# A change to a kernel

A Trainium2 kernel in raw Bass. Each change is traced through the code before it is run; then its result is given, and at the end why.

## The inputs

From the reference program:

~~~python
kernel_name = 'mk_vit_tower_cls_d1_tok_img1024_r4_1972a4'
~~~

The reference program's inputs, by name, type and shape:

~~~text
x: float32 [32, 64, 256, 4]
cls_tok: float32 [1, 1, 256]
L0_tok_Wq_w: float32 [64, 64]
L0_tok_Wq_b: float32 [64]
L0_tok_Wk_w: float32 [64, 64]
L0_tok_Wk_b: float32 [64]
L0_tok_Wv_w: float32 [64, 64]
L0_tok_Wv_b: float32 [64]
L0_tok_w_bias: float32 [256, 256]
L0_tok_out_w: float32 [256, 256]
L0_tok_out_b: float32 [256]
L0_tok_ln_g: float32 [256]
L0_tok_ln_b: float32 [256]
L0_tok_local_mask: bool [256, 256]
L0_attn_Wq: float32 [256, 256]
L0_attn_Wkv: float32 [256, 1280]
L0_attn_Wout: float32 [1024, 256]
L0_ffn_g1: float32 [256]
L0_ffn_Wq: float32 [256, 256]
L0_ffn_Wdkv: float32 [256, 128]
L0_ffn_Wuk: float32 [128, 256]
L0_ffn_Wuv: float32 [128, 256]
L0_ffn_Wo: float32 [256, 256]
L0_ffn_g2: float32 [256]
L0_ffn_gate_w: float32 [256, 8]
L0_ffn_w1: float32 [8, 256, 512]
L0_ffn_w2: float32 [8, 512, 256]
~~~

## The kernel

This version passes the check below. Parts that the changes do not touch are left out, as marked.

~~~python
from contextlib import ExitStack
import numpy as np
import concourse.bass as bass
from concourse import mybir
class Names:
    pass
F32 = mybir.dt.float32
F32R = mybir.dt.float32r
BF16 = mybir.dt.bfloat16
U8 = mybir.dt.uint8
I32 = mybir.dt.int32
U32 = mybir.dt.uint32
# ... lines 13 to 15 left out
P = 128
F, L, H = 64, 256, 4
MODEL = F * H
KT = MODEL // P
LT = L // P
SEQ = L + 1
# ... lines 22 to 26 left out
NEXP, HID = 8, 512
MT = HID // P
TOKT, TOKW = 5, 128
CHUNK = 66 * P
ROW = MODEL + 2
# ... lines 32 to 37 left out
def sbuf(nc, ctx, name, shape, dt=F32):
    return ctx.enter_context(nc.sbuf_tensor(name, shape, dt))
# ... lines 40 to 42 left out
def sems(nc, ctx, *names):
    held = [nc.alloc_semaphore(n) for n in names]
    ctx.callback(release, nc, held)
    return held
# ... lines 47 to 51 left out
def load_constants(nc, v, a):
    with ExitStack() as ctx:
# ... lines 54 to 80 left out
        ps = ctx.enter_context(nc.psum_tensor("ps0", [P, 8, 512], F32))
        (zeroed, tables, ld_bd, ld_w, ld_mask, ld_bias, ld_cls, ld_vcls, st_vcls, mask_f, wb_ready, wbT, bias_split,
         cls_stats, cls_norm, cls_T, cls_Tc, cls_proj, cls_sq, cls_ss, cls_rn, cls_unit, ld_qk, cls_mul, cls_sum,
         cls_pair, cls_step, cls_v, identr, cls_lift, cls_rstd, powers) = sems(
# ... lines 85 to 88 left out
        block = ctx.enter_context(nc.Block())
        @block.sync
        def _(sp):
# ... lines 92 to 108 left out
            for hh in range(2):
                rows = slice(hh * F, (hh + 1) * F)
                sp.dma_start(v.wkv_bd[rows, hh * F:(hh + 1) * F], a.wkT).then_inc(ld_bd, 16)
                sp.dma_start(v.wkv_bd[rows, P + hh * F:P + (hh + 1) * F], a.wvT).then_inc(ld_bd, 16)
                sp.dma_start(v.wq_bd[rows, hh * F:(hh + 1) * F], a.wqT).then_inc(ld_bd, 16)
# ... lines 114 to 136 left out
        def _(pool):
# ... lines 138 to 203 left out
        def _(act):
            act.wait_ge(wbT, 1)
            for s in range(LT):
                act.activation(v.ewT[:, s, :], ps[:, s, 0:L], ACT.Exp)
            act.wait_ge(cls_proj, 1)
            act.activation(sq[:, 0:512], ps[0:1, 3, :], ACT.Square).then_inc(cls_sq, 1)
            act.activation(sq[:, 512:1536], ps[0:1, 4:6, :].rearrange("p a n -> p (a n)"),
                           ACT.Square).then_inc(cls_sq, 1)
        @block.vector
        def _(dve):
# ... lines 214 to 218 left out
            dve.tensor_scalar(rstd[:, 1:2], mv[:, 1:2], LN_EPS, None, ALU.add).then_inc(cls_stats, 1)
# ... lines 220 to 250 left out
            dve.tensor_reduce(ss[:, 0:32], sq[:, 0:512].rearrange("p (g d) -> p g d", d=DK), AX.X,
                              ALU.add).then_inc(cls_ss, 1)
            dve.tensor_reduce(ss[:, 32:48], sq[:, 512:1536].rearrange("p (g d) -> p g d", d=DV), AX.X,
                              ALU.add).then_inc(cls_ss, 1)
# ... lines 255 to 271 left out
            dve.tensor_reduce(sums[:], qkw[:].rearrange("p w (h d) -> p w h d", d=DK), AX.X, ALU.add).then_inc(cls_sum, 1)
# ... lines 273 to 289 left out
            dve.tensor_reduce(pcr[:], pcm[:], AX.X, ALU.add).then_inc(cls_step, 1)
# ... lines 291 to 298 left out
        def _(pe):
            pe.wait_ge(tables, 1)
            pe.wait_ge(wb_ready, 1)
            for s in range(LT):
                for t in range(LT):
                    last = pe.transpose(ps[:, s, t * P:(t + 1) * P], wb[:, t, s * P:(s + 1) * P], v.ident[:])
            last.then_inc(wbT, 1)
            pe.wait_ge(cls_norm, 1)
            for k in range(KT):
                last = pe.transpose(ps[:, 2, k:k + 1], cn[:, k * P:(k + 1) * P], v.ident[0:1, 0:1])
            last.then_inc(cls_T, 1)
            pe.wait_ge(cls_Tc, 1)
            for k in range(KT):
                pe.matmul(ps[0:1, 3, :], cnT[:, k:k + 1], v.wqk[:, k, :], start=k == 0, stop=k == KT - 1)
            for n in range(2):
                for k in range(KT):
                    last = pe.matmul(ps[0:1, 4 + n, :], cnT[:, k:k + 1], v.wv[:, k, n * 512:(n + 1) * 512],
                                     start=k == 0, stop=k == KT - 1)
            last.then_inc(cls_proj, 1)
def mixer_and_attention(nc, v, a, nb):
    with ExitStack() as ctx:
# ... lines 320 to 373 left out
        ps = ctx.enter_context(nc.psum_tensor("psA", [P, 8, 512], F32))
        (x_loaded, x2_ready, q_done, kv_done, eq_done, ek_done, ev_done, den_done, den_t, den_r, num_done, y_done,
         hpre_done, ln_stats, ln_rooted, ln_done, h1_done, ln2_stats, ln2_rooted, xn_done, xn_T, xT_done) = sems(
# ... lines 377 to 379 left out
        (kT_done, kT_copied, k_sq, cls_done, prl_done, racl_done, k_lift, k_inv, v_done, v_sq, v_ss, v_lift, v_rn, v_c,
         v_ready, p_sq, p_hi, p_ready, acl_done, qT_done, qT_copied, q_sq, qn_done, q_lift, q_inv) = sems(
# ... lines 382 to 384 left out
        (sim_done, relu_done, prob_done, av_done, o_copied, o_sq, o_ss, ss_done, cleared) = sems(
            nc, ctx, "sim_done", "relu_done", "prob_done", "av_done", "o_copied", "o_sq", "o_ss", "ss_done", "cleared")
        (o_low, o_lift, o_rooted, o_norms, o_tanh, o_scale, sc_turned, sc_hi, sc_split, sc_spread, oT_done, out_done,
         h2_done, h2_stored, h1_kept, pool_step) = sems(
            nc, ctx, "o_low", "o_lift", "o_rooted", "o_norms", "o_tanh", "o_scale", "sc_turned", "sc_hi", "sc_split",
            "sc_spread", "oT_done", "out_done", "h2_done", "h2_stored", "h1_kept", "pool_step")
        block = ctx.enter_context(nc.Block())
# ... lines 392 to 394 left out
        VPIECES = ((0, 0, 4), (0, 1, 7), (1, 0, 5), (1, 1, 4))
# ... lines 396 to 407 left out
        def _(sp):
            def load_x(j):
                src = x_flat[bass.ds(j, 1)].rearrange("n c m -> c (n m)")
                sp.dma_start(xraw[0:F, 4:4 + L * H], src).then_inc(x_loaded, 16)
                sp.dma_start(xraw[F:P, 3:3 + L * H], src).then_inc(x_loaded, 16)
            def store(i):
                sp.wait_ge(h2_done, i + 1)
                sp.dma_start(a.hs[bass.ds(i, 1)].rearrange("n p m -> p (n m)"), h2[:]).then_inc(h2_stored, 16)
            load_x(0)
            sp.wait_ge(x2_ready, 1)
            load_x(1)
            with sp.Fori(2, nb) as j:
                at, done = sp.snap(j), sp.snap(j - 2)
                sp.wait_ge(x2_ready, j)
                load_x(at)
                store(done)
            store(nb - 2)
            store(nb - 1)
            sp.wait_ge(h2_stored, 16 * nb + 1)
        @block.gpsimd
        def _(pool):
# ... lines 429 to 433 left out
            def keep_h1(i, d):
                need(pool, h2_done, i)
                pool.wait_ge(h1_done, LT * i + LT)
                pool.sem_inc(pool_step, 1)
                pool.tensor_copy(h1k[:], h1[:, d]).then_inc(h1_kept, 1)
            def class_parts(j, e):
# ... lines 440 to 443 left out
                pool.sem_inc(pool_step, 1)
# ... lines 445 to 483 left out
        def _(act):
# ... lines 485 to 584 left out
        def _(dve):
            def layer_norm_stats(j, src, st, mvt, rs, sem):
# ... lines 587 to 593 left out
                dve.tensor_scalar(rs[:, 0], mvt[:, :, 1], LN_EPS, None, ALU.add).then_inc(sem, 1)
# ... lines 595 to 604 left out
            def denominators(j):
                dve.wait_ge(den_done, j + 1)
                dve.wait_ge(eq_done, j + 1)
                dve.scalar_tensor_tensor(den[:], eq[:], 1.0, ps[:, BDEN, :].rearrange("p (a n) -> p a n", a=2),
                                         ALU.add, ALU.mult).then_inc(den_t, 1)
                dve.wait_ge(den_t, j + 1)
                dve.reciprocal(rden[:], den[:]).then_inc(den_r, 1)
            def mixed_rows(j):
                dve.wait_ge(den_r, j + 1)
                dve.wait_ge(num_done, j + 1)
                dve.tensor_tensor(yT[:], ps[:, BNUM, :].rearrange("p (a n) -> p a n", a=2), rden[:],
                                  ALU.mult).then_inc(y_done, 1)
# ... lines 617 to 623 left out
            def first_norm(j, e):
# ... lines 625 to 627 left out
                for t in range(LT):
                    dve.scalar_tensor_tensor(h1[:, e, t], ln[:, t], rstd[:, 1, t:t + 1], v.b_ln[:], ALU.mult,
                                             ALU.add).then_inc(h1_done, 1)
# ... lines 631 to 644 left out
            def value_sums(j, n):
                t, half, _ = VPIECES[n]
                dve.wait_ge(v_sq, 4 * j + n + 1)
                dve.tensor_reduce(vss[:, t, 8 * half:8 * half + 8], vsq[:, n % 2].rearrange("p (g d) -> p g d", d=DV),
                                  AX.X, ALU.add).then_inc(v_ss, 1)
# ... lines 650 to 702 left out
            def result(i):
# ... lines 704 to 706 left out
                dve.tensor_tensor(h2[:], ps[:, BOUT, :], h1k[:].rearrange("p t n -> p (t n)"), ALU.add).then_inc(h2_done, 1)
# ... lines 708 to 792 left out
            dve.sem_inc(h2_stored, 1)
# ... lines 794 to 799 left out
        def _(pe):
# ... lines 801 to 837 left out
            def mixer_output(j):
                pe.wait_ge(y_done, j + 1)
# ... lines 840 to 897 left out
            def sim(i, d, p):
# ... lines 899 to 903 left out
                for t in range(LT):
                    for hh in range(2):
                        rows = slice(32 * (2 * g + hh), 32 * (2 * g + hh) + 32)
# ... lines 907 to 1050 left out
def class_tokens(nc, v, a, nb):
    NP = PAIRS * nb
    NT = NP // P
    with ExitStack() as ctx:
# ... lines 1055 to 1062 left out
        on = sbuf(nc, ctx, "b_on", [P, PAIRS, nb])
# ... lines 1064 to 1075 left out
        base = sbuf(nc, ctx, "b_base", [nb, MODEL])
        ps = ctx.enter_context(nc.psum_tensor("psB", [P, 8, 512], F32))
        (squared, norms_sum, norms, tanhed, scaled, unit, attn_out, h2_done, stat, y_done, ysq_done, rms, hn_done,
         hn_T, hT_done, c_done, cT_done, kv_done, v_copied, k_copied, vT_done, v_turned, spread, sc_turned,
         o_done, x_done, stored, lifted, rooted) = sems(
# ... lines 1081 to 1085 left out
        block = ctx.enter_context(nc.Block())
        oc = v.oclsT[:].rearrange("p a b -> p (a b)")
        @block.sync
        def _(sp):
            sp.wait_ge(v_copied, 1)
            sp.dma_start(a.vcls_mla[0:nb], vrow[:]).then_inc(stored, 16)
            sp.wait_ge(x_done, 2)
            rows = a.xs[0:nb * SEQ].rearrange("(n s) d -> n s d", s=SEQ)[:, 0, :]
            sp.dma_start(rows, x[:]).then_inc(stored, 16)
            rows = a.bs[0:nb * SEQ].rearrange("(n s) d -> n s d", s=SEQ)[:, 0, :]
            sp.dma_start(rows, base[:]).then_inc(stored, 16)
            sp.wait_ge(stored, 48)
        @block.gpsimd
        def _(pool):
            pool.wait_ge(lifted, 2)
            power(pool, nrm[:], ssum[:], v.root).then_inc(norms, 1)
            power(pool, rnm[:], ssm[:], v.inv_root).then_inc(norms, 1)
            pool.wait_ge(stat, 3)
            power(pool, rstd[:, 0:1], rstd[:, 4:5], v.inv_root).then_inc(rooted, 1)
            pool.wait_ge(rms, 2)
            power(pool, rstd[:, 3:4], rstd[:, 2:3], v.inv_root).then_inc(rooted, 1)
        @block.scalar
        def _(act):
            act.activation(sq[:], oc, ACT.Square).then_inc(squared, 1)
            act.wait_ge(norms, 1)
            act.activation(th[:], nrm[:], ACT.Tanh).then_inc(tanhed, 1)
            act.wait_ge(y_done, 1)
            act.activation(ysq[:], y[:], ACT.Square).then_inc(ysq_done, 1)
        @block.vector
        def _(dve):
# ... lines 1116 to 1126 left out
            dve.tensor_tensor(h2c[:], ps[0:nb, 1, 0:MODEL], v.cls32[0:nb, :], ALU.add).then_inc(h2_done, 1)
# ... lines 1128 to 1132 left out
            dve.tensor_scalar(rstd[:, 4:5], mv[:, 1:2], LN_EPS, None, ALU.add).then_inc(stat, 1)
            dve.wait_ge(rooted, 1)
            dve.tensor_scalar(y[:], h2c[:], mv[:, 0:1], rstd[:, 0:1], ALU.subtract, ALU.mult).then_inc(y_done, 1)
            dve.wait_ge(ysq_done, 1)
            dve.tensor_reduce(rstd[:, 1:2], ysq[:], AX.X, ALU.add).then_inc(rms, 1)
            dve.wait_ge(rms, 1)
            dve.tensor_scalar(rstd[:, 2:3], rstd[:, 1:2], 1.0 / MODEL, RMS_EPS, ALU.mult, ALU.add).then_inc(rms, 1)
# ... lines 1140 to 1148 left out
            dve.tensor_scalar(v.kclsT[:], ps[:, 6, 0:GROUPS * nb].rearrange("p (g n) -> p g n", g=GROUPS), v.onerow[:, 0:1],
                              None, ALU.add).then_inc(k_copied, 1)
# ... lines 1151 to 1157 left out
            dve.tensor_tensor(x[:], ps[0:nb, 7, 0:MODEL], y[:], ALU.add).then_inc(x_done, 1)
            dve.wait_ge(x_done, 1)
            dve.tensor_tensor(base[:], x[:], h2c[:], ALU.add).then_inc(x_done, 1)
        @block.tensor
        def _(pe):
# ... lines 1163 to 1197 left out
def latent_attention(nc, v, a, nb):
    with ExitStack() as ctx:
# ... lines 1200 to 1224 left out
        on = sbuf(nc, ctx, "m_on", [P, LT, MODEL])
        oT = sbuf(nc, ctx, "m_oT", [P, KT, L])
        x = sbuf(nc, ctx, "m_x", [P, LT, MODEL])
        base = sbuf(nc, ctx, "m_base", [P, LT, MODEL])
# ... lines 1229 to 1231 left out
        ps = ctx.enter_context(nc.psum_tensor("psC", [P, 8, 512], F32))
        (pad_done, preset, h2_loaded, vc_loaded, stored, ln_stats, rooted, y_done, kept, hn_done, hn_T, hT_done, lat_done,
         cT_done, k_done, k_copied, v_done, v_copied, q_done, q_copied, kcls_done, pool_step) = sems(
# ... lines 1235 to 1237 left out
        (s_done, max_done, nm_done, qx_done, t_done, c_done, exp_done, pc_done, pv_done, o_copied, back_done, rec_done,
         on_done, on_turned, oT_done, wo_done, x_done, base_done) = sems(
# ... lines 1240 to 1242 left out
        block = ctx.enter_context(nc.Block())
# ... lines 1244 to 1258 left out
        def _(sp):
            def load_h2(j, d, loaded):
                need(sp, h2_loaded, loaded)
                sp.dma_start(h2[:, d].rearrange("p t n -> p (t n)"),
                             a.hs[bass.ds(j, 1)].rearrange("n p m -> p (n m)")).then_inc(h2_loaded, 16)
# ... lines 1264 to 1268 left out
            def results(i, done):
                sp.wait_ge(x_done, done)
                sp.dma_start(xs_rows[bass.ds(i, 1)].rearrange("n (t p) d -> p (n t) d", p=P), x[:]).then_inc(stored, 16)
                sp.wait_ge(base_done, done)
                sp.dma_start(bs_rows[bass.ds(i, 1)].rearrange("n (t p) d -> p (n t) d", p=P),
                             base[:]).then_inc(stored, 16)
# ... lines 1275 to 1290 left out
            sp.dma_start(a.xs[nb * SEQ:nb * SEQ + pad].rearrange("(p r) d -> p (r d)", p=zparts), zrow[:]).then_inc(stored, 16)
            sp.dma_start(a.bs[nb * SEQ:nb * SEQ + pad].rearrange("(p r) d -> p (r d)", p=zparts), zrow[:]).then_inc(stored, 16)
# ... lines 1293 to 1299 left out
            sp.wait_ge(stored, 32 * nb + 32)
        @block.gpsimd
        def _(pool):
            def roots(j):
                pool.wait_ge(ln_stats, 8 * j + 8)
                power(pool, scale[:], below[:], v.inv_root).then_inc(rooted, 1)
            def keep(j, d):
                need(pool, base_done, j - 1)
                pool.wait_ge(y_done, LT * j + LT)
                pool.sem_inc(pool_step, 1)
                pool.tensor_tensor(hyk[:, d], h2[:, d], y[:], ALU.add).then_inc(kept, 1)
                pool.tensor_copy(yk[:, d], y[:]).then_inc(kept, 1)
            def sample(i, d, before, behind):
                if behind == 2:
                    roots(i + 2)
                if behind:
                    keep(i + 1, 1 - d)
            pool.memset(vc[:], 0.0).then_inc(preset, 1)
            pool.memset(V[:], 0.0).then_inc(preset, 1)
            pool.wait_ge(preset, 2)
            pool.affine_select(out=vc[:], in_=vc[:], compare_op=ALU.not_equal, fill=1.0, base=-DK,
                               pattern=[[0, 2], [0, GROUPS], [1, P]], channel_multiplier=-32).then_inc(preset, 1)
            pool.memset(V[:, :, :, :, DK:DK + 1], 1.0).then_inc(preset, 1)
            pool.memset(nm[:], 0.0).then_inc(preset, 1)
            pool.memset(zrow[:], 0.0).then_inc(pad_done, 1)
            roots(0)
            keep(0, 0)
            roots(1)
            samples(pool, sample, lambda i, d: None)
        @block.scalar
        def _(act):
# ... lines 1331 to 1401 left out
        def _(dve):
            def norm_stats(j, d):
# ... lines 1404 to 1411 left out
                dve.tensor_scalar(below[:, 0], mv[:, :, 1], LN_EPS, None, ALU.add).then_inc(ln_stats, 1)
# ... lines 1413 to 1417 left out
                dve.tensor_scalar(below[:, 1], share[:], RMS_EPS, None, ALU.add).then_inc(ln_stats, 1)
            def normalise(j, d):
                dve.wait_ge(rooted, j + 1)
                need(dve, kept, 2 * j)
                for t in range(LT):
                    dve.tensor_scalar(y[:, t], h2[:, d, t], mv[:, t, 0:1], scale[:, 0, t:t + 1], ALU.subtract,
                                      ALU.mult).then_inc(y_done, 1)
                need(dve, hn_T, j)
                dve.wait_ge(y_done, LT * j + LT)
# ... lines 1427 to 1429 left out
            def class_keys(j, d):
                dve.tensor_copy(kT[:, d, :, 0], v.kclsT[:, :, bass.ds(j, 1)].rearrange("p a b -> p (a b)")).then_inc(kcls_done, 1)
                dve.tensor_copy(kb[:, d], v.kblk[:, bass.ds(j, 1)].rearrange("p a g h -> p (a g) h")).then_inc(kcls_done, 1)
# ... lines 1433 to 1438 left out
            def lower_queries(i, d, g):
                dve.wait_ge(nm_done, 4 * i + g + 1)
                dve.tensor_tensor(qx[:, g % 2], ps[:, OB + g % 2, L:2 * L], qT[:, d, g], ALU.add).then_inc(qx_done, 1)
# ... lines 1442 to 1450 left out
            def result(i, d):
                dve.wait_ge(wo_done, i + 1)
                dve.wait_ge(stored, 32 * i + 32)
                dve.wait_ge(kept, 2 * i + 2)
                out = ps[:, BB, :].rearrange("p (t n) -> p t n", t=LT)
                dve.tensor_tensor(x[:], out, yk[:, d], ALU.add).then_inc(x_done, 1)
                dve.tensor_tensor(base[:], out, hyk[:, d], ALU.add).then_inc(base_done, 1)
# ... lines 1458 to 1492 left out
        def _(pe):
# ... lines 1494 to 1532 left out
            def scores(i, d, g):
# ... lines 1534 to 1544 left out
                for t in (1, 0):
                    cols, keys_t = (slice(0, SEQ), SEQ) if t else (slice(SEQ, SEQ + 1 + P), 1 + P)
                    for h in range(4):
                        rows = slice(32 * h, 32 * h + 32)
# ... lines 1549 to 1563 left out
            def lowered_scores(i, d, g):
                pe.wait_ge(qx_done, 4 * i + g + 1)
                for t in range(LT):
                    for h in range(4):
                        rows = slice(32 * h, 32 * h + 32)
# ... lines 1569 to 1679 left out
def load_experts(nc, v, a):
    with ExitStack() as ctx:
        NST = 4
        stage = sbuf(nc, ctx, "w_stage", [P, NST, KT * HID])
        w_loaded = sems(nc, ctx, *[f"w_loaded{n}" for n in range(NST)])
        hi_done, lo_done, g_loaded, misc = sems(nc, ctx, "w_hi", "w_lo", "g_loaded", "d_misc")
        block = ctx.enter_context(nc.Block())
        parts = [(v.w1h, v.w1l, e) for e in range(NEXP)] + [(v.w2h, v.w2l, e) for e in range(NEXP)]
        @block.sync
        def _(sp):
            sp.dma_start(v.g2[:], a.g2.partition_broadcast(P)).then_inc(g_loaded, 16)
            sp.dma_start(v.gate[:], a.gate_w.rearrange("(k p) e -> p k e", p=P)).then_inc(g_loaded, 16)
            for n, (h, _, e) in enumerate(parts):
                if n >= NST:
                    sp.wait_ge(lo_done, n - NST + 1)
                if h is v.w1h:
                    src = a.w1[e].rearrange("(k p) n -> p k n", p=P)
                    dst = stage[:, n % NST].rearrange("p (k n) -> p k n", k=KT)
                else:
                    src = a.w2[e].rearrange("(m p) d -> p m d", p=P)
                    dst = stage[:, n % NST].rearrange("p (m d) -> p m d", m=MT)
                sp.dma_start(dst, src).then_inc(w_loaded[n % NST], 16)
            sp.wait_ge(g_loaded, 32)
        @block.scalar
        def _(act):
            for n, (h, _, e) in enumerate(parts):
                act.wait_ge(w_loaded[n % NST], 16 * (n // NST + 1))
                act.activation(h[:, e], stage[:, n % NST], ACT.Copy).then_inc(hi_done, 1)
        @block.gpsimd
        def _(pool):
            pool.memset(v.inv_root_d[:], -0.5)
            pool.memset(v.zeros[:], 0.0).then_inc(misc, 1)
            pool.iota(v.token_no[:], pattern=[[P, v.groups * TOKT + 1]], base=0, channel_multiplier=1).then_inc(misc, 1)
            pool.memset(v.ones_d[:], 1.0)
            for e in range(NEXP):
                pool.memset(v.region[:, e:e + 1], float(e * v.rows_e))
            pool.iota(v.tile_no[:], pattern=[[1, v.tile_no.shape[1]]], base=0, channel_multiplier=0)
            pool.memset(v.lower[:], 1.0).then_inc(misc, 1)
            pool.memset(v.before[:], 1.0).then_inc(misc, 1)
# ... lines 1719 to 1727 stand in the diff
                               pattern=[[1, NEXP], [-1, NEXP]], channel_multiplier=0)
            pool.affine_select(out=v.before[:], in_=v.before[:], compare_op=ALU.is_gt, fill=0.0, base=0,
                               pattern=[[1, P]], channel_multiplier=-1)
            pool.affine_select(out=v.identd[:], in_=v.identd[:], compare_op=ALU.not_equal, fill=1.0, base=0,
                               pattern=[[-1, P]], channel_multiplier=1)
        @block.vector
        def _(dve):
            for n, (h, l, e) in enumerate(parts):
                dve.wait_ge(hi_done, n + 1)
                dve.tensor_tensor(l[:, e], stage[:, n % NST], h[:, e].bitcast(F32), ALU.subtract).then_inc(lo_done, 1)
def route(nc, v, a, groups):
    with ExitStack() as ctx:
# ... lines 1740 to 1742 left out
        tn = sbuf(nc, ctx, "d_tn", [P, 2, 2, TOKT, ROW])
# ... lines 1744 to 1752 left out
        second = sbuf(nc, ctx, "d_second", [P, TOKT, NEXP])
# ... lines 1754 to 1759 left out
        idx = sbuf(nc, ctx, "d_idx", [P, 2, 2, TOKT], U32)
        ps = ctx.enter_context(nc.psum_tensor("psR", [P, 8, 512], F32))
        x_loaded = sems(nc, ctx, "r_x0", "r_x1")
        (x_sq, rms, rooted, tn_done, t_T, tT_done, lg_done, lg_copied, ranked, chosen, eb_done, ex_done, counted,
         placed, slots, gates, step, idle_clear, rows_out) = sems(
            nc, ctx, "r_x_sq", "r_rms", "r_rooted", "r_tn", "r_t_T", "r_tT", "r_lg", "r_lg_copied", "r_ranked",
            "r_chosen", "r_eb", "r_ex", "r_counted", "r_placed", "r_slots", "r_gates", "r_step", "r_idle", "r_rows")
        block = ctx.enter_context(nc.Block())
        xs = a.xs[0:groups * TOKT * P].rearrange("(c t p) d -> c p t d", t=TOKT, p=P)
        @block.sync
        def _(sp):
            for n in range(v.idle_rows // P):
                r = NEXP * v.rows_e + n * P
                sp.dma_start(v.xg[r:r + P], v.zeros[:]).then_inc(idle_clear, 16)
            for g in range(groups):
                if g >= 2:
                    sp.wait_ge(tn_done, 2 * TOKT * (g - 1))
                    sp.wait_ge(x_sq, TOKT * (g - 1))
                sp.dma_start(x[:, g % 2], xs[g]).then_inc(x_loaded[g % 2], 16)
            sp.wait_ge(idle_clear, 16 * (v.idle_rows // P))
        @block.gpsimd
        def _(pool):
            def root(g):
                pool.wait_ge(rms, g + 1)
                power(pool, ms[:, g % 2, 2], ms[:, g % 2, 1], v.inv_root_d).then_inc(rooted, 1)
            root(0)
            root(1)
            for g in range(groups):
                pool.wait_ge(slots, g + 1)
                for t in range(TOKT):
                    for s in range(2):
                        sent = 2 * (TOKT * g + t) + s
                        if sent:
                            pool.wait_ge(rows_out, 16 * sent)
                        pool.indirect_dma_start(
                            v.xg, bass.IndirectOffsetOnAxis(ap=idx[:, g % 2, s, t:t + 1], axis=0),
                            tn[:, g % 2, s, t], None).then_inc(rows_out, 16)
                if g + 2 < groups:
                    root(g + 2)
            pool.wait_ge(rows_out, 32 * TOKT * groups)
        @block.scalar
        def _(act):
            def squares(g):
                act.wait_ge(x_loaded[g % 2], 16 * (g // 2 + 1))
                if g:
                    act.wait_ge(x_sq, TOKT * g)
                for t in range(TOKT):
                    act.activation(xsq[:, t], x[:, g % 2, t], ACT.Square,
                                   accum_out=ms[:, g % 2, 0, t:t + 1]).then_inc(x_sq, 1)
            squares(0)
            squares(1)
            for g in range(groups):
                act.wait_ge(t_T, g + 1)
                for n in range(3):
                    cols = min(512, TOKT * MODEL - 512 * n)
                    b = 3 * (g % 2) + n
                    act.activation(tT[:, b, 0:cols], ps[:, b, 0:cols], ACT.Copy).then_inc(tT_done, 1)
                act.wait_ge(lg_done, g + 1)
                if g >= 2:
                    act.wait_ge(ranked, g - 1)
                act.activation(lg[:, g % 2], ps[:, 6, 0:TOKT * NEXP].rearrange("p (t e) -> p t e", t=TOKT),
                               ACT.Copy).then_inc(lg_copied, 1)
                act.wait_ge(eb_done, g + 1)
                act.activation(ex[:, g % 2], eb[:, g % 2], ACT.Exp).then_inc(ex_done, 1)
                if g + 2 < groups:
                    act.wait_ge(rooted, g + 1)
                    squares(g + 2)
        @block.vector
        def _(dve):
            def mean_square(g):
                dve.wait_ge(x_sq, TOKT * g + TOKT)
                dve.tensor_scalar(ms[:, g % 2, 1], ms[:, g % 2, 0], 1.0 / MODEL, RMS_EPS, ALU.mult,
                                  ALU.add).then_inc(rms, 1)
            def rms_norm(g):
                dve.wait_ge(rooted, g + 1)
                if g >= 2:
                    dve.wait_ge(t_T, g - 1)
                    dve.wait_ge(rows_out, 32 * TOKT * (g - 1))
                for t in range(TOKT):
                    for s in range(2):
# ... lines 1840 to 1846 stand in the diff
            rms_norm(0)
            mean_square(1)
            for g in range(groups):
                s = STEPS * g
                dve.wait_ge(lg_copied, g + 1)
                one_e = lg[:, g % 2].unsqueeze(3).to_broadcast([P, TOKT, NEXP, NEXP])
                other = lg[:, g % 2].unsqueeze(2).to_broadcast([P, TOKT, NEXP, NEXP])
# ... lines 1854 to 1863 left out
                dve.tensor_tensor(gt[:], gt[:], eqm[:], ALU.add).then_inc(step, 1)
                dve.wait_ge(step, s + 5)
                dve.tensor_reduce(rank[:], gt[:], AX.X, ALU.add).then_inc(step, 1)
# ... lines 1867 to 1872 left out
                dve.tensor_tensor(second[:], exs[:], sab[:, 1], ALU.mult).then_inc(step, 1)
                dve.wait_ge(step, s + 9)
                dve.tensor_reduce(eb[:, g % 2], second[:], AX.X, ALU.add).then_inc(eb_done, 1)
                if g + 1 < groups:
# ... lines 1877 to 1879 left out
                dve.tensor_tensor(pos[:], ps[:, 7, 0:TOKT * NEXP].rearrange("p (t e) -> p t e", t=TOKT),
                                  v.fill[:, g % 2].unsqueeze(1).to_broadcast([P, TOKT, NEXP]),
                                  ALU.add).then_inc(step, 1)
                dve.tensor_tensor(v.fill[:, (g + 1) % 2], ps[:, 7, TOKT * NEXP:(TOKT + 1) * NEXP], v.fill[:, g % 2],
                                  ALU.add).then_inc(placed, 1)
# ... lines 1885 to 1888 left out
                dve.tensor_reduce(slot[:], posab[:], AX.X, ALU.add).then_inc(step, 1)
# ... lines 1890 to 1892 left out
                dve.tensor_scalar(es[:], ex[:, g % 2], 1.0, None, ALU.add).then_inc(step, 1)
                dve.wait_ge(step, s + 13)
                dve.reciprocal(tn[:, g % 2, 0, :, MODEL], es[:]).then_inc(gates, 1)
                dve.wait_ge(gates, 2 * g + 2)
                dve.tensor_tensor(tn[:, g % 2, 1, :, MODEL], ex[:, g % 2], tn[:, g % 2, 0, :, MODEL],
                                  ALU.mult).then_inc(slots, 1)
                if g + 2 < groups:
                    mean_square(g + 2)
        @block.tensor
        def _(pe):
            def turn(g):
# ... lines 1904 to 1906 left out
                for t in range(TOKT):
                    for k in range(KT):
                        c = (t % 2) * MODEL + k * P
                        last = pe.transpose(ps[:, 3 * (g % 2) + t // 2, c:c + P], tn[:, g % 2, 0, t, k * P:(k + 1) * P],
# ... lines 1911 to 1936 left out
def plan(nc, v):
    with ExitStack() as ctx:
        n_tab = v.tile_no.shape[1]
# ... lines 1940 to 1952 left out
        step, tails, cleared = sems(nc, ctx, "p_step", "p_tails", "p_cleared")
        block = ctx.enter_context(nc.Block())
        fill = v.fill[0:1, v.groups % 2]
        @block.sync
        def _(sp):
            sp.wait_ge(tails, 1)
            for ex in range(NEXP):
                r = sp.value_load(tail[0:1, ex:ex + 1], min_val=ex * v.rows_e, max_val=(ex + 1) * v.rows_e - P)
                sp.dma_start(v.xg[bass.ds(r, P)], v.zeros[:]).then_inc(cleared, 16)
            sp.wait_ge(cleared, 16 * NEXP)
        @block.vector
        def _(dve):
# ... lines 1965 to 1968 left out
            dve.tensor_scalar(up[:], n[:], float(P - 1), None, ALU.add).then_inc(step, 1)
# ... lines 1970 to 1976 left out
            dve.tensor_scalar(skip[:], tiles[:], -float(P), float(v.rows_e), ALU.mult, ALU.add).then_inc(step, 1)
            dve.wait_ge(step, 6)
            dve.tensor_reduce(ends[:], sums[:], AX.X, ALU.add).then_inc(step, 1)
# ... lines 1980 to 1985 left out
            dve.tensor_reduce(e[:], past[:], AX.X, ALU.add).then_inc(step, 1)
            dve.wait_ge(step, 10)
            dve.tensor_reduce(row[:], moved[:], AX.X, ALU.add).then_inc(step, 1)
            dve.wait_ge(step, 11)
            dve.tensor_scalar(v.tile_e[:], e[:], float(NEXP - 1), None, ALU.min).then_inc(step, 1)
            dve.wait_ge(step, 12)
            dve.scalar_tensor_tensor(v.tile_row[:], b[:], float(P), row[:], ALU.mult, ALU.add).then_inc(step, 1)
def experts(nc, v, out):
    with ExitStack() as ctx:
        XD = 4
        x = sbuf(nc, ctx, "e_x", [P, XD, ROW])
        meta = sbuf(nc, ctx, "e_meta", [P, XD, 2])
        xh = sbuf(nc, ctx, "e_xh", [P, 2, KT, P], F32R)
        xl = sbuf(nc, ctx, "e_xl", [P, 2, KT, P], F32R)
# ... lines 2000 to 2012 stand in the diff
        HB, SB, XB, YB = 0, 2, 4, 6
        @block.sync
        def _(sp):
            def load(b, d):
                row = sp.value_load(v.tile_row[0:1, bass.ds(b, 1)], min_val=0, max_val=top)
                sp.dma_start(x[:, d], v.xg[bass.ds(row, P)]).then_inc(x_loaded[d], 16)
            for b in range(XD + 3):
                if b >= XD:
                    sp.wait_ge(x_lo, b - XD + 1)
                load(b, b % XD)
            with sp.Fori(0, (n_tiles - 1) // XD) as i:
                for d in range(XD):
                    sp.wait_ge(x_lo, XD * i + d + 4)
                    load(sp.snap(XD * i + d + XD + 3), (d + 3) % XD)
            n_loads = n_tiles - 1 + XD + 3
            for d in range(XD):
# ... lines 2029 to 2047 stand in the diff
                act.wait_ge(x_T, n)
                act.activation(xh[:, d].rearrange("p k n -> p (k n)"), ps[:, XB + d, 0:MODEL],
                               ACT.Copy).then_inc(x_hi, 1)
            def silu(d, n):
                act.wait_ge(hid_done, n)
                act.activation(S[:, d], ps[:, HB + d, :], ACT.Silu).then_inc(silu_done, 1)
            def s_high(d, n):
                act.wait_ge(s_T, n)
                act.activation(sh[:, d].rearrange("p k n -> p (k n)"), ps[:, SB + d, :], ACT.Copy).then_inc(s_hi, 1)
            x_high(0, 1)
            x_high(1, 2)
            silu(0, 1)
            s_high(0, 1)
            x_high(0, 3)
            with act.Fori(0, (n_tiles - 1) // 2) as i:
                for d in range(2):
                    silu(1 - d, 2 * i + d + 2)
                    s_high(1 - d, 2 * i + d + 2)
                    x_high(1 - d, 2 * i + d + 4)
        @block.vector
        def _(dve):
            def x_low(b, n):
                d = b % 2
                dve.wait_ge(x_hi, n)
                dve.tensor_copy(meta[:, b % XD], x[:, b % XD, MODEL:ROW])
                dve.tensor_tensor(xl[:, d].rearrange("p k n -> p (k n)"), ps[:, XB + d, 0:MODEL],
                                  xh[:, d].rearrange("p k n -> p (k n)").bitcast(F32), ALU.subtract).then_inc(x_lo, 1)
            def s_low(d, n):
                dve.wait_ge(s_hi, n)
# ... lines 2077 to 2087 stand in the diff
            s_low(0, 1)
            x_low(2, 3)
            with dve.Fori(0, (n_tiles - 1) // XD) as i:
                for d in range(XD):
                    take(d, XD * i + d + 1)
                    s_low((d + 1) % 2, XD * i + d + 2)
                    x_low(d + 3, XD * i + d + 4)
            take(n_tiles - 1, n_tiles)
        @block.tensor
        def _(pe):
            now = [pe.alloc_register(f"expert_now{n}") for n in range(XD)]
            ahead = [pe.alloc_register(f"expert_next{n}") for n in range(XD)]
            def read_experts(regs, at):
                pe.load(regs, v.tile_e[0:1, bass.ds(at, XD)])
            def part(w, e, c, n):
                return w[:, bass.ds(e, 1), c:c + n].rearrange("p a n -> p (a n)")
            def turn_x(b):
                for k in range(KT):
                    last = pe.transpose(ps[:, XB + b % 2, k * P:(k + 1) * P], x[:, b % XD, k * P:(k + 1) * P],
                                        v.identd[:])
                last.then_inc(x_T, 1)
            def hidden(d, e):
# ... lines 2110 to 2115 left out
                last.then_inc(hid_done, 1)
            def turn_s(d):
                for m in range(MT):
                    last = pe.transpose(ps[:, SB + d, m * P:(m + 1) * P], S[:, d, m * P:(m + 1) * P], v.identd[:])
                last.then_inc(s_T, 1)
            def output(d, e, lows):
                pe.wait_ge(s_hi, lows)
                for m in range(MT):
                    c = m * MODEL
                    pe.matmul(ps[:, YB + d, 0:MODEL], sh[:, d, m], part(v.w2h, e, c, MODEL), start=m == 0, stop=False)
                    pe.matmul(ps[:, YB + d, 0:MODEL], sh[:, d, m], part(v.w2l, e, c, MODEL), start=False, stop=False)
                pe.wait_ge(s_lo, lows)
                for m in range(MT):
                    last = pe.matmul(ps[:, YB + d, 0:MODEL], sl[:, d, m], part(v.w2h, e, m * MODEL, MODEL),
                                     start=False, stop=m == MT - 1)
                last.then_inc(w2_done, 1)
# ... lines 2132 to 2137 left out
            pe.wait_ge(x_lo, 1)
            hidden(0, known(now[0]))
            pe.wait_ge(silu_done, 1)
# ... lines 2141 to 2143 left out
            with pe.Fori(0, (n_tiles - 1) // XD) as i:
                es = [known(r) for r in now]
                for d in range(XD):
                    pe.wait_ge(x_lo, XD * i + d + 2)
                    if d == XD - 1:
                        es.append(known(ahead[0]))
                    hidden((d + 1) % 2, es[d + 1])
                    if d == XD - 2:
                        read_experts(ahead, pe.snap(XD * i + XD))
                    output(d % 2, es[d], XD * i + d + 1)
                    pe.wait_ge(silu_done, XD * i + d + 2)
                    turn_s((d + 1) % 2)
                    pe.wait_ge(x_loaded[(d + 3) % XD], 16 * i + (16 if d == 0 else 32))
                    turn_x(d + 3)
# ... lines 2158 to 2163 stand in the diff
    v = Names()
    with ExitStack() as ctx:
        v.cls_row = sbuf(nc, ctx, "cls_row", [1, MODEL])
        v.cls32 = sbuf(nc, ctx, "cls32", [32, MODEL])
        v.wqk = sbuf(nc, ctx, "wqk", [P, KT, 512])
        v.wv = sbuf(nc, ctx, "wv", [P, KT, 1024])
        v.wkv_bd = sbuf(nc, ctx, "wkv_bd", [P, 2 * P])
# ... lines 2171 to 2206 left out
        mixer_and_attention(nc, v, a, nb)
        class_tokens(nc, v, a, nb)
        latent_attention(nc, v, a, nb)
    v.groups = nb * SEQ // (TOKT * P) + 1
    tokens = v.groups * TOKT * P
    v.rows_e = tokens + P
# ... lines 2213 to 2218 stand in the diff
        v.lower = sbuf(nc, ctx, "lower", [P, NEXP, NEXP])
        v.upto = sbuf(nc, ctx, "upto", [P, NEXP, NEXP])
        v.before = sbuf(nc, ctx, "before", [P, P], BF16)
# ... lines 2222 to 2228 stand in the diff
        v.tile_e = sbuf(nc, ctx, "tile_e", [1, n_tab], I32)
        v.tile_row = sbuf(nc, ctx, "tile_row", [1, n_tab], I32)
        v.inv_root_d = sbuf(nc, ctx, "inv_root_d", [P, 1])
        v.g2 = sbuf(nc, ctx, "g2b", [P, MODEL])
        v.gate = sbuf(nc, ctx, "gate", [P, KT, NEXP])
        v.w1h, v.w1l, v.w2h, v.w2l = [sbuf(nc, ctx, n, [P, NEXP, KT * HID], F32R)
                                      for n in ("w1h", "w1l", "w2h", "w2l")]
        load_experts(nc, v, a)
# ... lines 2237 to 2242 stand in the diff
    g = {n: np.asarray(x) for n, x in inputs.items()}
    wkv = g["L0_attn_Wkv"].reshape(MODEL, HEADS, DK + DV)
    wk, wv = wkv[:, :, :DK].reshape(MODEL, HEADS * DK), wkv[:, :, DK:].reshape(MODEL, HEADS * DV)
    arrays = {
        "x": g["x"], "cls_tok": g["cls_tok"].reshape(1, MODEL),
        "wqT": g["L0_tok_Wq_w"].T, "wkT": g["L0_tok_Wk_w"].T, "wvT": g["L0_tok_Wv_w"].T,
# ... lines 2249 to 2253 left out
        "wqk": np.concatenate([g["L0_attn_Wq"], wk], axis=1), "wv": wv, "wout": g["L0_attn_Wout"],
        "g1": g["L0_ffn_g1"].reshape(1, MODEL), "ffn_wq": g["L0_ffn_Wq"], "wdkv": g["L0_ffn_Wdkv"],
        "wukv": np.concatenate([g["L0_ffn_Wuk"], g["L0_ffn_Wuv"]], axis=1), "wo": g["L0_ffn_Wo"],
# ... lines 2257 to 2259 left out
    nb = g["x"].shape[0]
    rows = -(-nb * SEQ // CHUNK) * CHUNK
    nc = bacc.Bacc("TRN2", target_bir_lowering=False, num_devices=1)
    args, launched = {}, {}
    for name, x in arrays.items():
        x = np.ascontiguousarray(x)
        launched["in_" + name] = x
        args[name] = nc.dram_tensor("in_" + name, x.shape, mybir.dt.from_np(x.dtype), kind="ExternalInput").ap()
# ... lines 2268 to 2294 left out
    a.xs = nc.dram_tensor("xs", (rows, MODEL), F32, kind="Internal").ap()
    a.bs = nc.dram_tensor("bs", (rows, MODEL), F32, kind="Internal").ap()
    a.hs = nc.dram_tensor("hs", (nb, P, LT * MODEL), F32, kind="Internal").ap()
    a.vcls_attn = nc.dram_tensor("vcls_attn", (1, HEADS * DV), F32, kind="Internal").ap()
    a.vcls_mla = nc.dram_tensor("vcls_mla", (nb, MODEL), F32, kind="Internal").ap()
    out = nc.dram_tensor("out_rows", (rows, MODEL), F32, kind="ExternalOutput").ap()
# ... lines 2301 to 2303 left out
~~~

## The check

Each version is built for the chip and then run in the instruction-level simulator with its race detector on. The run must end, and the outputs must be finite and agree with the reference within bounds. A version can fail by a data race, a semaphore race, a deadlock, NaN or inf, wrong values, a read of memory that it has not written, or a refusal by the build. The simulator fills memory that was never written with NaN and refuses most reads of bytes that still belong to an earlier tile.

## Change 1, to the kernel above

~~~diff
--- before.py
+++ after.py
@@ -1719,9 +1719,10 @@
             pool.memset(v.upto[:], 1.0).then_inc(misc, 1)
             pool.memset(v.identd[:], 0.0).then_inc(misc, 1)
             pool.wait_ge(misc, 6)
-            pool.tensor_copy(v.token[:], v.token_no[:]).then_inc(misc, 1)
-            pool.wait_ge(misc, 7)
-            pool.tensor_copy(v.zeros[:, MODEL + 1:MODEL + 2], v.token[:, v.groups * TOKT:v.groups * TOKT + 1])
+            for s in range(2):
+                pool.tensor_scalar(v.token[:, s], v.token_no[:], float(s * v.rows), None, ALU.add).then_inc(misc, 1)
+            pool.wait_ge(misc, 8)
+            pool.tensor_copy(v.zeros[:, MODEL + 1:MODEL + 2], v.token[:, 0, v.groups * TOKT:v.groups * TOKT + 1])
             pool.affine_select(out=v.lower[:], in_=v.lower[:], compare_op=ALU.is_gt, fill=0.0, base=0,
                                pattern=[[1, NEXP], [-1, NEXP]], channel_multiplier=0)
             pool.affine_select(out=v.upto[:], in_=v.upto[:], compare_op=ALU.is_ge, fill=0.0, base=0,
@@ -1840,7 +1841,7 @@
                         dve.scalar_tensor_tensor(tn[:, g % 2, s, t, 0:MODEL], x[:, g % 2, t], ms[:, g % 2, 2, t:t + 1],
                                                  v.g2[:], ALU.mult, ALU.mult).then_inc(tn_done, 1)
                 for s in range(2):
-                    dve.tensor_copy(tn[:, g % 2, s, :, MODEL + 1], v.token[:, g * TOKT:(g + 1) * TOKT])
+                    dve.tensor_copy(tn[:, g % 2, s, :, MODEL + 1], v.token[:, s, g * TOKT:(g + 1) * TOKT])
             STEPS = 13
             dve.tensor_copy(v.fill[:, 0], v.region[:]).then_inc(placed, 1)
             mean_square(0)
@@ -2000,13 +2001,13 @@
         S = sbuf(nc, ctx, "e_S", [P, 2, HID])
         sh = sbuf(nc, ctx, "e_sh", [P, 2, MT, P], F32R)
         sl = sbuf(nc, ctx, "e_sl", [P, 2, MT, P], F32R)
-        y = sbuf(nc, ctx, "e_y", [P, 2, MODEL])
-        dest = sbuf(nc, ctx, "e_dest", [P, 2], U32)
+        y = sbuf(nc, ctx, "e_y", [P, XD, MODEL])
+        dest = sbuf(nc, ctx, "e_dest", [P, XD], U32)
         ps = ctx.enter_context(nc.psum_tensor("psE", [P, 8, 512], F32))
         x_loaded = sems(nc, ctx, *[f"e_x{d}" for d in range(XD)])
-        x_T, x_hi, x_lo, hid_done, silu_done, s_T, s_hi, s_lo, w2_done, y_done, y_free, added = sems(
+        x_T, x_hi, x_lo, hid_done, silu_done, s_T, s_hi, s_lo, w2_done, y_done, y_free, put = sems(
             nc, ctx, "e_x_T", "e_x_hi", "e_x_lo", "e_hid", "e_silu", "e_s_T", "e_s_hi", "e_s_lo", "e_w2", "e_y",
-            "e_y_free", "e_added")
+            "e_y_free", "e_put")
         block = ctx.enter_context(nc.Block())
         n_tiles = v.n_tiles
         top = v.xg.shape[0] - P
@@ -2029,19 +2030,22 @@
                 sp.wait_ge(x_loaded[d], 16 * ((n_loads + XD - 1 - d) // XD))
         @block.gpsimd
         def _(pool):
-            def add_rows(d):
-                pool.indirect_dma_start(out, bass.IndirectOffsetOnAxis(ap=dest[:, d:d + 1], axis=0), y[:, d], None,
-                                        compute_op=ALU.add).then_inc(added, 16)
-            pool.sem_inc(y_free, 2)
-            pool.wait_ge(y_done, 1)
-            add_rows(0)
-            with pool.Fori(0, (n_tiles - 1) // 2) as i:
-                for d in range(2):
-                    pool.wait_ge(y_done, 2 * i + d + 2)
-                    pool.wait_ge(added, 32 * i + 16 * d + 16)
+            def put_rows(b, n):
+                pool.wait_ge(y_done, n + 1)
+                if b:
+                    pool.wait_ge(put, 16 * n)
                     pool.sem_inc(y_free, 1)
-                    add_rows(1 - d)
-            pool.wait_ge(added, 16 * n_tiles)
+                pool.indirect_dma_start(v.planes, bass.IndirectOffsetOnAxis(ap=dest[:, b % XD:b % XD + 1], axis=0),
+                                        y[:, b % XD], None).then_inc(put, 16)
+            pool.sem_inc(y_free, XD)
+            turns = (n_tiles - 1) // XD
+            put_rows(0, 0)
+            with pool.Fori(0, turns) as i:
+                for d in range(XD):
+                    put_rows(d + 1, XD * i + d + 1)
+            for b in range(turns * XD + 1, n_tiles):
+                put_rows(b, b)
+            pool.wait_ge(put, 16 * n_tiles)
         @block.scalar
         def _(act):
             def x_high(d, n):
@@ -2077,11 +2081,11 @@
                 dve.tensor_tensor(sl[:, d].rearrange("p k n -> p (k n)"), ps[:, SB + d, :],
                                   sh[:, d].rearrange("p k n -> p (k n)").bitcast(F32), ALU.subtract).then_inc(s_lo, 1)
             def take(b, n):
-                d = b % 2
+                d, r = b % 2, b % XD
                 dve.wait_ge(w2_done, n)
                 dve.wait_ge(y_free, n)
-                dve.tensor_copy(dest[:, d:d + 1], meta[:, b % XD, 1:2])
-                dve.tensor_scalar(y[:, d], ps[:, YB + d, 0:MODEL], meta[:, b % XD, 0:1], None,
+                dve.tensor_copy(dest[:, r:r + 1], meta[:, b % XD, 1:2])
+                dve.tensor_scalar(y[:, r], ps[:, YB + d, 0:MODEL], meta[:, b % XD, 0:1], None,
                                   ALU.mult).then_inc(y_done, 1)
             x_low(0, 1)
             x_low(1, 2)
@@ -2158,6 +2162,50 @@
                 for have, new in zip(now, ahead):
                     pe.reg_mov(have, new)
             output((n_tiles - 1) % 2, known(now[0]), n_tiles)
+def merge(nc, v, out):
+    with ExitStack() as ctx:
+        ND = 3
+        base = sbuf(nc, ctx, "f_base", [P, ND, TOKT, MODEL])
+        first = sbuf(nc, ctx, "f_first", [P, ND, TOKT, MODEL])
+        second = sbuf(nc, ctx, "f_second", [P, ND, TOKT, MODEL])
+        loaded = sems(nc, ctx, *[f"f_in{n}" for n in range(ND)])
+        stored = sems(nc, ctx, *[f"f_st{n}" for n in range(ND)])
+        paired, summed = sems(nc, ctx, "f_pair", "f_sum")
+        block = ctx.enter_context(nc.Block())
+        size = v.groups * TOKT * P
+        mine = out[0:size].rearrange("(c t p) d -> c p t d", t=TOKT, p=P)
+        firsts = v.planes[0:size].rearrange("(c t p) d -> c p t d", t=TOKT, p=P)
+        seconds = v.planes[v.rows:v.rows + size].rearrange("(c t p) d -> c p t d", t=TOKT, p=P)
+        @block.sync
+        def _(sp):
+            for g in range(v.groups):
+                if g >= ND:
+                    sp.wait_ge(stored[g % ND], 16 * (g // ND))
+                sp.dma_start(base[:, g % ND], mine[g]).then_inc(loaded[g % ND], 16)
+                sp.dma_start(first[:, g % ND], firsts[g]).then_inc(loaded[g % ND], 16)
+                sp.dma_start(second[:, g % ND], seconds[g]).then_inc(loaded[g % ND], 16)
+        @block.gpsimd
+        def _(pool):
+            for g in range(v.groups):
+                pool.wait_ge(loaded[g % ND], 48 * (g // ND + 1))
+                pool.tensor_tensor(first[:, g % ND, 0:2], first[:, g % ND, 0:2], second[:, g % ND, 0:2],
+                                   ALU.add).then_inc(paired, 1)
+        @block.vector
+        def _(dve):
+            for g in range(v.groups):
+                d = g % ND
+                dve.wait_ge(loaded[d], 48 * (g // ND + 1))
+                dve.tensor_tensor(first[:, d, 2:TOKT], first[:, d, 2:TOKT], second[:, d, 2:TOKT],
+                                  ALU.add).then_inc(paired, 1)
+                dve.wait_ge(paired, 2 * g + 2)
+                dve.tensor_tensor(base[:, d], base[:, d], first[:, d], ALU.add).then_inc(summed, 1)
+        @block.scalar
+        def _(act):
+            for g in range(v.groups):
+                act.wait_ge(summed, g + 1)
+                act.dma_start(mine[g], base[:, g % ND]).then_inc(stored[g % ND], 16)
+            for n in range(ND):
+                act.wait_ge(stored[n], 16 * ((v.groups + ND - 1 - n) // ND))
 def build(nc, a, out):
     nb = a.x.shape[0]
     a.bs = out
@@ -2213,6 +2261,8 @@
     v.n_tiles = 2 * tokens // P + NEXP - 1
     n_tab = v.n_tiles - 1 + 8
     v.idle_rows = (n_tab - 2 * tokens // P) * P
+    v.rows = a.xs.shape[0]
+    v.planes = nc.dram_tensor("planes", (2 * v.rows, MODEL), F32, kind="Internal").ap()
     v.xg = nc.dram_tensor("xg", (NEXP * v.rows_e + v.idle_rows, ROW), F32, kind="Internal").ap()
     with ExitStack() as ctx:
         v.identd = sbuf(nc, ctx, "identd", [P, P])
@@ -2222,7 +2272,7 @@
         v.ones_d = sbuf(nc, ctx, "ones_d", [P, P], BF16)
         v.zeros = sbuf(nc, ctx, "zeros", [P, ROW])
         v.token_no = sbuf(nc, ctx, "token_no", [P, v.groups * TOKT + 1], I32)
-        v.token = sbuf(nc, ctx, "token", [P, v.groups * TOKT + 1])
+        v.token = sbuf(nc, ctx, "token", [P, 2, v.groups * TOKT + 1])
         v.region = sbuf(nc, ctx, "region", [P, NEXP])
         v.fill = sbuf(nc, ctx, "fill", [P, 2, NEXP])
         v.tile_no = sbuf(nc, ctx, "tile_no", [1, n_tab], I32)
@@ -2237,6 +2287,7 @@
         route(nc, v, a, v.groups)
         plan(nc, v)
         experts(nc, v, out)
+    merge(nc, v, out)
 def kernel(**inputs):
     import concourse.bacc as bacc
     from concourse.bass_utils import run_bass_kernel_spmd as run
~~~

### Trace

1. The diff, hunk by hunk.
   - Constants: `v.token` gets two planes, filled by two `tensor_scalar`; `misc` goes to 8.
   - Route: column `MODEL + 1` of `tn` comes from `v.token[:, s, ...]`.
   - Experts: `y` and `dest` get XD = 4 slots; semaphore `added` becomes `put`.
   - Pool: `add_rows` becomes `put_rows`, a plain scatter into `v.planes`, with `y_free` starting at 4.
   - `take` uses slot `r = b % XD`.
   - New `merge`: buffers `base`, `first`, `second` with 3 slots; semaphores `loaded[3]`, `stored[3]`, `paired`, `summed`; queues SP, Pool, DVE, ACT.
   - Build: `v.rows`, DRAM `planes`, the `v.token` shape and the call of `merge`.

2. Sizes. `nb` is the first dimension of `x`, 32. With nb = 32: nb*SEQ = 8224, rows = 8448, groups = 8224 // 640 + 1 = 13, tokens = 8320, n_tiles = 2*65 + 7 = 137. These numbers serve below; the logic of the later steps needs only groups of at least 2.

3. `v.token`. The printed incs before the hunk are zeros 1, iota 2, lower 3, before 4, upto 5, identd 6. The two new ops give 7 and 8, and `wait_ge(misc, 8)` covers both before the copy out of plane 0. Only Pool increments `misc`, and all increments are counted. Input is I32, output F32, immediate 0.0 or 8448.0. The largest value, 8448 + 8447, is below 2^24, so fp32 is exact. `v.rows` is set in the build before `load_experts`. Plane 0 keeps the old values.

4. Destinations. Token t with s = 0 goes to row t, and with s = 1 to 8448 + t, at most 16767 of 16896 rows. Idle rows go to 8320 + p, at most 8447, so they do not enter plane 1. Does one scatter repeat an index? A tail of cleared rows inside a tile has consecutive p, hence distinct destinations. Repeats between tiles write to rows that `merge` never reads, and step 5 orders those scatters.

5. `put_rows`. First call: b = 0, n = 0: `wait_ge(y_done, 1)`, scatter from slot 0. Trip i = 0: n = 1, 2, 3, 4 with slots 1, 2, 3, 0; each waits `put >= 16 * n`, so the preceding scatter has fully landed and only one is in flight. Middle trip i = 17: n = 69 to 72, slots 1, 2, 3, 0. Last trip i = 33: n = 133 to 136. The tail range is (137, 137), empty. The final wait is 16*137 = 2192, the exact total.

6. Can DVE overwrite a slot still being read? `take` number n waits `y_free >= n`. The count is 4 at the start and 4 + k once k scatters have landed. Take 5 (slot 0) needs 5, so scatter 1 landed. Take 137 (b = 136, slot 0) needs 133 landed scatters, and the slot's last user was number 133. Only Pool increments `y_free`. There is no deadlock: take n needs n - 4 scatters, and scatter n needs take n. `dest` is written on DVE before the `y` op whose increment Pool waits for; ScalarE and VectorE queues are strict FIFO by the Trainium skill's PSUM page, and neither DVE op reads the other's output.

7. Space. The four weight tensors take 4 * 32768 = 131072 bytes. Experts adds about 25 KB and the small constants about 6 KB, well under 208 KiB. Route grows by 264 bytes. `merge` stands outside the `with`, and holds 3 * 15360 = 46080 bytes.

8. `merge`, what it reads. Planes rows 0..8319 and 8448..16767: each token, padding included, is sent once per s, so both ranges are filled before experts ends with its `put` wait. `mine` is `out`, also `a.bs`, filled by the earlier stages; the size of `pad` is left out of the print, but the earlier accumulating scatter touched the same rows.

9. `merge`, slot reuse. Loads of g = 3 wait `stored[0] >= 16`, g = 12 waits `stored[0] >= 64`. A store of g follows `summed >= g + 1`. `loaded[d]` gets 48 per use, and the next use is issued only after the store, so its waits see exact totals. End waits: 16*5, 16*4, 16*4 for groups {0,3,6,9,12}, {1,4,7,10}, {2,5,8,11}: exact.

10. `merge`, the `paired` wait. Two engines increment it: Pool after columns 0:2 and DVE after 2:TOKT. DVE then does `wait_ge(paired, 2 * g + 2)` and reads all of `first[:, d]`. Question: does the count 2g + 2 mean both halves of group g are finished? Pool's only wait in its loop is `wait_ge(loaded[g % ND], ...)`; nothing ties it to DVE's progress on g. SP loads groups 0, 1 and 2 with no wait on anything.

11. By hand, g = 0. Loads 0 and 1 have landed. Pool finishes g = 0 (count 1) and g = 1 (count 2). DVE has issued its own add for g = 0, which is still running. The wait for 2 is met with no increment from DVE. The next DVE op, `tensor_tensor(base[:, d], base[:, d], first[:, d], ALU.add)`, then reads `first[:, 0, 2:5]` that its predecessor is still writing. The Trainium skill's Vector engine page states that a same-engine read after write is not safe without a semaphore, so the FIFO does not close this.

12. Is the other half covered? DVE can have added at most g + 1 by this wait, so 2g + 2 implies at least g + 1 from Pool: Pool's half of g is done. Only DVE's own half is unprotected. For g = 5: DVE has 5 counted, Pool may have 7 (groups 0 to 6, since slots for 6 free up after store 3), total 12 = 2*5 + 2, with DVE's sixth add uncounted. At the last group, g = 12, the value 26 is the full total of both engines, so that wait alone is exact.

13. Do typical timings hide it? Each group brings three loads of 640 KiB, several microseconds, against about one microsecond for an add, so the values would probably come out right in a run. The ordering fault stays: Pool's increment for g + 1 and DVE's for g are unordered, and either can satisfy the same wait.

14. Weighing. The scatter and the four-slot ring close on `put` and `y_free`; shapes, bounds and space close. What remains is `paired`, shared by Pool and DVE with intermediate waits, which different increments can meet. The detector should report this as a semaphore race; the resulting data race on `first[:, d, 2:TOKT]` is the alternative name for it. The forecast is a failure by semaphore race in `merge`.

Verdict before the run: it fails with a semaphore race (chance of passing: 8 in 100).

### Result

The version failed with a semaphore race.

~~~text
SemaphoreRace: Pool (I-9190) increments semaphore 106:f_pair from 3 to 4 and is not ordered after DVE (I-9218)'s wait for it >= 2, which can be met by DVE (I-9216) (incremented it to 1) and also by this update: on hardware the wait may pass after either.
~~~

## Trying a fix

Steps 10 to 12 found it: f_pair is `paired`, and the wait for 2 is g = 0. DVE (I-9216) made count 1; Pool (I-9190), reaching 4, is the run-ahead. Each engine needs its own count, so a lead by Pool cannot replace DVE's increment.

~~~diff
--- before.py
+++ after.py
@@ -2171,5 +2171,5 @@
         loaded = sems(nc, ctx, *[f"f_in{n}" for n in range(ND)])
         stored = sems(nc, ctx, *[f"f_st{n}" for n in range(ND)])
-        paired, summed = sems(nc, ctx, "f_pair", "f_sum")
+        paired, rest_paired, summed = sems(nc, ctx, "f_pair", "f_rest", "f_sum")
         block = ctx.enter_context(nc.Block())
         size = v.groups * TOKT * P
@@ -2197,6 +2197,7 @@
                 dve.wait_ge(loaded[d], 48 * (g // ND + 1))
                 dve.tensor_tensor(first[:, d, 2:TOKT], first[:, d, 2:TOKT], second[:, d, 2:TOKT],
-                                  ALU.add).then_inc(paired, 1)
-                dve.wait_ge(paired, 2 * g + 2)
+                                  ALU.add).then_inc(rest_paired, 1)
+                dve.wait_ge(paired, g + 1)
+                dve.wait_ge(rest_paired, g + 1)
                 dve.tensor_tensor(base[:, d], base[:, d], first[:, d], ALU.add).then_inc(summed, 1)
         @block.scalar
~~~

Pool alone now raises `paired` and DVE alone `rest_paired`, once per group, so each wait for g + 1 means that half of group g is done; later increments follow the counted ones in their own queue. Slot reuse still follows both waits through `summed` and `stored`. One more semaphore is held. The remaining risk is a fault elsewhere in `merge` or the scatter that this one hid. Chance of passing: 90 in 100.

The patched version passed the check.

The pass confirms that one count per engine closes the race; the patched version was not run on a chip. The patch cures the fault and gives up no overlap or part of the change: Pool may still run ahead. The text before the patch calls I-9190 "the run-ahead", but the message names no group: "from 3 to 4" may also be Pool's second increment after DVE's second, so a lead in that run is not shown.

## Why change 1 failed

The deciding rule: where every increment is 1, as here, an increment that a `>=` wait does not count is safe only when it is ordered after the wait or after the increments that the wait counted. For the wait of group g, Pool's increments for groups g + 1 and g + 2 came after Pool's own counted one, but neither after DVE's counted one nor after the wait; from g + 3 on, `summed` and `stored` put them after the wait. Before the change there was no `merge`; the accumulating scatters counted on `added`, which their queue alone raised.

On a chip, the wait could pass before DVE's own add has completed. The measured stale reads on the Trainium skill's Vector engine page are of a scalar statistic or a just-written tail, however. Here the reading add streams columns `0:2` first, so actual damage is unclear.

The trace in hindsight. The forecast was right. Step 11 decided it, and step 12 correctly limits the exposure to DVE's half; its remark on 26 at the last of 13 groups holds too. Step 2's nb = 32 is the first dimension of `x`; the fault needs only two groups. Step 8 leaned on the left-out `pad`. Step 13's timing view was not tested by a run. The patched version keeps the scatter ring, the planes and the slot reuse, which settles those doubts for the simulator only.

To carry over. When work on one buffer is split between two engines that share a semaphore, check whether one engine can run a group ahead and supply the other's share of an intermediate count; an engine that reads back its own earlier write needs an explicit drain or a wait that cannot be met before that write has completed.
